# A change to a kernel

A Trainium2 kernel in raw Bass. Each change is traced through the code before it is run; then its result is given, and at the end why.

## The inputs

From the reference program:

~~~python
kernel_name = 'mk_macaron_d2_jaxref_r8_ab7d76'
~~~

The reference program's inputs, by name, type and shape:

~~~text
L0_attn_x: float32 [4, 1024, 256]
L0_attn_Wq: float32 [256, 256]
L0_attn_bq: float32 [256]
L0_attn_Wk: float32 [256, 256]
L0_attn_bk: float32 [256]
L0_attn_Wv: float32 [256, 256]
L0_attn_bv: float32 [256]
L0_attn_Wo: float32 [256, 256]
L0_attn_bo: float32 [256]
L0_ffn_w_router: float32 [256, 16]
L0_ffn_we1: float32 [16, 256, 128]
L0_ffn_we3: float32 [16, 256, 128]
L0_ffn_we2: float32 [16, 128, 256]
L0_ffn_ws1: float32 [256, 512]
L0_ffn_ws3: float32 [256, 512]
L0_ffn_ws2: float32 [512, 256]
L1_attn_Wq: float32 [256, 256]
L1_attn_Wk: float32 [256, 256]
L1_attn_Wv: float32 [256, 256]
L1_attn_Wp: float32 [256, 256]
L1_ffn_lut: float32 [16]
L1_ffn_gate_idx: int32 [688, 256]
L1_ffn_up_idx: int32 [688, 256]
L1_ffn_down_idx: int32 [256, 688]
~~~

## The kernel

This version passes the check below. Parts that the changes do not touch are left out, as marked.

~~~python
import concourse.bass as bass
from concourse import mybir
from contextlib import ExitStack
import itertools
ALU = mybir.AluOpType
ACT = mybir.ActivationFunctionType
AX = mybir.AxisListType
F32 = mybir.dt.float32
F32R = mybir.dt.float32r
BF16 = mybir.dt.bfloat16
I32 = mybir.dt.int32
P = 128
TOK = 4096
D = 256
KD = D // P
TILE = 512
SUB = TILE // P
TILES = TOK // TILE
# ... lines 19 to 21 left out
def wait_alone(engine, sem, value, passed):
    engine.wait_ge(sem, value)
    engine.sem_inc(passed, 1)
HEADS = 16
HD = D // HEADS
SEQ = 1024
BATCH = TOK // SEQ
QT = SEQ // P
VW = 32
BIG = -1e30
QUAD = P // VW
QUADS = HEADS // QUAD
SPLIT = 3
# ... lines 35 to 66 left out
def project_phase(nc, name, x_in, w_qkv, b_qkv, q_dram, k_dram, v_sb, consts, combine=None, lookup=None):
# ... lines 68 to 71 left out
    NQ = 4 * TILES
    with ExitStack() as ctx:
        def sb(n, shape, dt=F32):
            return ctx.enter_context(nc.sbuf_tensor(f"{name}_{n}", shape, dt))
# ... lines 76 to 78 left out
        def sem(n):
            sems.append(ctx.enter_context(nc.semaphore(f"{name}_{n}")))
            return sems[-1]
        w_raw = sb("w_raw", [P, 3, KD, D])
        w_hi = sb("w_hi", [P, 3, KD, D], F32R)
        w_lo = sb("w_lo", [P, 3, KD, D], F32R)
# ... lines 85 to 96 left out
        if biased:
            b_col = sb("b_col", [P, 4])
# ... lines 99 to 108 left out
        b_loaded = sem("b_loaded")
        w_hi_ready = sem("w_hi_ready")
# ... lines 111 to 169 left out
        v_v = v_sb[:, :].rearrange("p (b h k w) -> p b h k w", b=BATCH, h=HEADS, k=QT)
        def x_complete(engine, t):
            engine.wait_ge(x_loaded[t % RX], 16 * (t // RX + 1))
            if combine:
# ... lines 174 to 179 stand in the diff
                def load_x(t):
                    if t >= RX:
                        if combine:
                            sp.wait_ge(x_stored[t % RX], 16 * (t // RX))
                        sp.wait_ge(xn_ready, t - RX + 1)
                    sp.dma_start(x_sb[:, t % RX, :, :], x_in_v[t, :, :, :]).then_inc(x_loaded[t % RX], 16)
# ... lines 186 to 205 left out
                load_x(0)
                for n, w in enumerate(w_qkv):
                    sp.dma_start(w_raw[:, n, :, :], w.rearrange("(k p) o -> p k o", p=P)).then_inc(w_loaded, 16)
                if lookup:
                    sp.dma_start(lut_row[:, :], lut.rearrange("(a n) -> a n", a=1).to_broadcast([P, LUT])).then_inc(lut_loaded, 16)
                    load_idx(0)
                for t in range(1, RX):
# ... lines 213 to 220 stand in the diff
                    for c in range(1, CHUNKS - 1):
                        load_idx(c)
                for t in range(TILES):
# ... lines 224 to 228 left out
                    for m in range(4):
                        dram = (q_dram, k_dram)[m // 2]
                        rows = slice((m % 2) * P, (m % 2 + 1) * P)
                        sp.wait_ge(parts_ready, t * 4 + m + 1)
                        sp.dma_start(dram[t // 2, :, rows, (t % 2) * TILE:(t % 2 + 1) * TILE].rearrange("l r t -> r l t"),
# ... lines 234 to 247 left out
            def _(pool):
                def rstd_of(n):
# ... lines 250 to 258 left out
                    pool.tensor_tensor(shift[:, b, :], minus[:, :], rstd[:, b, :], ALU.mult).then_inc(shift_ready, 1)
# ... lines 260 to 272 left out
                pool.memset(pads[:, :, HD:VW], 0.0).then_inc(ones_ready, 1)
                pool.wait_ge(ones_ready, 1)
                pool.memset(pads[:, :, HD], 1.0).then_inc(ones_ready, 1)
                pool.wait_ge(ones_ready, 2)
            @block.tensor
            def _(pe):
# ... lines 279 to 290 left out
                def project(t, m):
                    if t:
                        pe.wait_ge(rest_ready, (t - 1) * 4 + m + 1)
                    n, cols = m // 2, slice((m % 2) * P, (m % 2 + 1) * P)
                    pairs = []
# ... lines 296 to 298 left out
                    chain(qk_ps[:, m, :], pairs).then_inc(qk_full, 1)
                def values(t, half):
                    if t:
                        pe.wait_ge(v_ready, (t - 1) * 2 + half + 1)
                    for s in range(2):
                        toks = slice((2 * half + s) * P, (2 * half + s + 1) * P)
                        pairs = []
# ... lines 306 to 353 left out
            def _(act):
# ... lines 355 to 363 left out
                def second(t, m):
                    act.wait_ge(rest_ready, 4 * t + m + 1)
                    act.activation(parts[:, t % 2, m, 1, :], rest[:, m % 2, :], ACT.Copy).then_inc(second_ready, 1)
# ... lines 367 to 372 left out
                def normalise(n):
                    act.wait_ge(shift_ready, n + 1)
                    if n >= 2:
                        act.wait_ge(t_full, KD * (n - 2) + KD)
                    for s in range(SUB):
                        last = act.activation(xn[:, n % 2, s, :], x_sb[:, n % RX, s, :], ACT.Identity, bias=shift[:, n % 2, s:s + 1],
                                              scale=rstd[:, n % 2, s:s + 1])
                    last.then_inc(xn_ready, 1)
                def x_hi(n, kd):
                    act.wait_ge(t_full, KD * n + kd + 1)
                    act.activation(xT_hi[:, n % 2, kd, :], t_ps[:, (KD * n + kd) % TB, :], ACT.Copy).then_inc(xh_ready, 1)
                def read_idx(c):
                    act.wait_ge(idx_loaded[idx_slot(c)], 48 if c == CHUNKS - 1 else 48 * (c + 1))
                    act.activation(idx_b[:, c * 3 * D:(c + 1) * 3 * D], idx_int[:, idx_slot(c), :], ACT.Copy).then_inc(idx_ready, 1)
                def copy_found(piece):
                    act.wait_ge(mask_used, (piece + 1) * LUT)
                    if piece >= 2:
                        act.wait_ge(found_stored[piece % 2], 16 * (piece // 2))
# ... lines 391 to 399 stand in the diff
                        read_idx(c)
                    copy_found(0)
                normalise(0)
# ... lines 403 to 406 left out
                if not combine:
                    normalise(1)
# ... lines 409 to 434 left out
            def _(dve):
# ... lines 436 to 438 left out
                def find_moments(n):
# ... lines 440 to 450 left out
                    dve.tensor_scalar(minus[:, :], moments[:, :, 0], -1.0, None, ALU.mult).then_inc(minus_ready, 1)
                def x_lo(n, kd):
                    dve.wait_ge(xh_ready, KD * n + kd + 1)
                    dve.tensor_tensor(xT_lo[:, n % 2, kd, :], t_ps[:, (KD * n + kd) % TB, :], xT_hi[:, n % 2, kd, :].bitcast(F32),
                                      ALU.subtract).then_inc(t_free, 1)
                def take_first(t, m):
# ... lines 457 to 460 left out
                    if biased:
                        dve.scalar_tensor_tensor(out=rest[:, m % 2, :], in0=qk_ps[:, m, :], scalar=b_col[:, m:m + 1], in1=one,
                                                 op0=ALU.add, op1=ALU.subtract).then_inc(rest_ready, 1)
                    else:
                        dve.tensor_tensor(rest[:, m % 2, :], qk_ps[:, m, :], one, ALU.subtract).then_inc(rest_ready, 1)
# ... lines 466 to 481 left out
                if lookup:
# ... lines 483 to 485 left out
                    for l in range(1, SPLIT):
                        dve.wait_ge(lut_step, 2 * l - 1)
                        dve.tensor_tensor(lut_rest[:, l - 1, :], lut_rest[:, l - 2, :] if l > 1 else lut_row[:, :], lut_part[:, l - 1, :],
                                          ALU.subtract).then_inc(lut_step, 1)
                        dve.wait_ge(lut_step, 2 * l)
                        dve.tensor_copy(lut_part[:, l, :], lut_rest[:, l - 1, :]).then_inc(lut_step, 1)
                    dve.wait_ge(lut_step, 2 * SPLIT - 1)
                    for k in range(0, LUT, 4):
                        wide = [P, 4, SPLIT, P]
                        dve.tensor_tensor(diag[:, k:k + 4, :, :], identb[:, :].unsqueeze(1).unsqueeze(1).to_broadcast(wide),
                                          lut_part[:, :, k:k + 4].rearrange("p l k -> p k l").unsqueeze(3).to_broadcast(wide),
# ... lines 497 to 503 stand in the diff
                        for quarter in range(4):
                            masks(half, quarter)
# ... lines 506 to 508 left out
                if biased:
                    dve.memset(ones[:, :].bitcast(F32), 1.0)
                    dve.wait_ge(bv_hi_ready, 1)
                    dve.tensor_tensor(bv_parts[:, 1, :], bv_row[:, :], bv_parts[:, 0, :].bitcast(F32), ALU.subtract)\
# ... lines 513 to 568 left out
def score_banks(quads, banks):
    last = [0] * banks
    units, turns = [], []
    at = use = 0
    def place(width):
        nonlocal at, use
        if at + width > banks:
            at = 0
# ... lines 577 to 579 left out
        at = (at + width) % banks
# ... lines 581 to 589 left out
INVERT_AFTER = (15, 19)
ROUND_AFTER = {3: 0, 15: 1, 40: 2}
PROJECT_AFTER = {17: 0, 23: 1, 29: 2, 35: 3, 41: 4}
def heads_phase(nc, name, q_dram, k_dram, v_sb, o_dram, inv_dram, x_in, x_out, w_o, b_o, consts):
    identb = consts["identb"]
    R = 3
    NQ = BATCH * QUADS
    UNITS = QUAD * QT
    PIECES = QUAD * len(STEPS)
    S = len(STEPS)
    NB = 3
# ... lines 601 to 607 stand in the diff
    scale = float(HD) ** -0.5
# ... lines 609 to 616 stand in the diff
        return TURN_AT[m][1] + 1
    def quad_over(n):
        return unit_over(UNITS * (n + 1) - 1)
    def masks_until(G):
        n, s = divmod(G, S)
        return n * len(DIAGONAL) + sum(d <= s for d in DIAGONAL)
    with ExitStack() as ctx:
        def sb(n, shape, dt=F32):
            return ctx.enter_context(nc.sbuf_tensor(f"{name}_{n}", shape, dt))
# ... lines 626 to 628 left out
        def sem(n):
            sems.append(ctx.enter_context(nc.semaphore(f"{name}_{n}")))
            return sems[-1]
        q_st = sb("q_st", [P, R, QUAD, SEQ], BF16)
        k_st = sb("k_st", [P, R, QUAD, SEQ], BF16)
        row_max = sb("row_max", [P, 2, UNITS])
        max_rest = sb("max_rest", [P, 2, UNITS])
        max_parts = sb("max_parts", [P, 2, SPLIT * UNITS], BF16)
        turned = sb("turned", [P, 2, P], BF16)
        causal = sb("causal", [P, SEQ], BF16)
        masked_s = sb("masked_s", [P, 4, SEQ], BF16)
        probs = sb("probs", [P, NR, QUAD, TILE])
        oT = sb("oT", [P, 2, TILE])
        w_raw = sb("w_raw", [P, KD, D])
        w_hi = sb("w_hi", [P, KD, D], F32R)
# ... lines 644 to 651 stand in the diff
        s_ps = ps("s_ps", [P, SB, TILE])
        st_ps = ps("st_ps", [P, NB, TILE])
        o_ps = ps("o_ps", [P, OB, TILE])
        stack_loaded = [sem(f"stack_loaded{r}") for r in range(R)]
        neg_loaded = [sem(f"neg_loaded{r}") for r in range(2)]
        o_stored = [sem(f"o_stored{r}") for r in range(2)]
# ... lines 658 to 668 left out
        o_free = sem("o_free")
        w_loaded = sem("w_loaded")
# ... lines 671 to 681 stand in the diff
        lo_ready = sem("lo_ready")
        x_loaded = [sem(f"x_loaded{t}") for t in range(TILES)]
# ... lines 684 to 690 left out
        def rows_of(t):
            batches = BATCH - 1
            b, half = divmod(t, HALVES)
            at = (b % batches * HEADS * QT * VW) + (HALVES * (b // batches) + half) * KD * TILE
            return v_sb[:, at:at + KD * TILE].rearrange("p (k t) -> p k t", k=KD)
        def x_of(t):
            if t < RX or t == TILES - 1:
                return x_sb[:, t % (TILES - 1), :, :]
# ... lines 699 to 722 stand in the diff
                    sp.dma_start(o_dram[b, quad, :, half * TILE:(half + 1) * TILE], oT[:, half, :]).then_inc(o_stored[half], 16)
                def put_max(m):
# ... lines 725 to 752 stand in the diff
                    sp.dma_start(x_of(t), x_in_v[t, :, :, :]).then_inc(x_loaded[t], 16)
                def store_x(t):
                    sp.wait_ge(y_free, 2 * t + 2)
                    sp.dma_start(x_out_v[t, :, :, :], x_of(t)).then_inc(x_stored if t else x0_stored, 16)
                def output_ahead(n):
                    b, quad = divmod(n, QUADS)
# ... lines 759 to 774 stand in the diff
                if biased:
                    sp.dma_start(b_row[:, :], b_o.rearrange("(a d) -> a d", a=1).to_broadcast([P, D])).then_inc(b_loaded, 16)
                load(2)
                put_max(0)
                for n in range(NQ):
                    if 1 <= n < NQ - 2:
# ... lines 781 to 785 left out
                    if n + 1 < NQ:
                        put_max(n + 1)
                    if n == 0:
# ... lines 789 to 807 stand in the diff
                def split_max(m):
                    p = m % 2
                    part = [max_parts[:, p, l * UNITS:(l + 1) * UNITS] for l in range(SPLIT)]
# ... lines 811 to 815 left out
                    pool.tensor_tensor(max_rest[:, p, :], row_max[:, p, :], part[0], ALU.subtract).then_inc(part_step, 1)
# ... lines 817 to 819 left out
                    pool.tensor_tensor(part[2], max_rest[:, p, :], part[1], ALU.subtract).then_inc(parts_ready, 1)
                def mask(n, s):
                    G = n * S + s
                    pool.wait_ge(exp_done, QUAD * (G + 1))
                    d = probs[:, G % NR, :, 0:P]
                    pool.affine_select(out=d, in_=d, compare_op=ALU.is_ge, fill=0.0, base=0, pattern=[[0, QUAD], [1, P]],
# ... lines 826 to 828 left out
                pool.affine_select(out=causal[:, SEQ - P:], in_=causal[:, SEQ - P:], compare_op=ALU.is_ge, fill=BIG, base=0,
                                   pattern=[[-1, P]], channel_multiplier=1).then_inc(causal_ready, 1)
                pool.wait_ge(causal_ready, 1)
# ... lines 832 to 840 stand in the diff
                    if t == 0:
                        pool.wait_ge(b_loaded, 16)
                    pool.wait_ge(x_loaded[t], 16)
                    xs = x_of(t)
                    pool.tensor_tensor(xs, xs, b_row[:, :].unsqueeze(1).to_broadcast([P, SUB, D]), ALU.add).then_inc(xb_ready, 1)
                split_max(0)
                for n in range(NQ):
                    b, quad = divmod(n, QUADS)
                    for s in DIAGONAL:
                        if s == SUB * 2 and n + 1 < NQ:
# ... lines 851 to 859 left out
            def _(pe):
                def unit(g):
# ... lines 862 to 864 left out
                    if k == 0:
                        pe.wait_ge(stack_loaded[r], LOAD * (n // R + 1))
# ... lines 867 to 875 left out
                def turn_max(m):
                    at, _, over = TURN_AT[m]
# ... lines 878 to 881 left out
                def scores_t(n, s, h):
# ... lines 883 to 887 left out
                    pe.matmul(st_ps[:, v % NB, 0:w], k_st[0:ROWS, n % R, h, j * P:(j + 1) * P],
                              q_st[0:ROWS, n % R, h, first:first + w], start=True, stop=True).then_inc(st_full, 1)
                def times_v(G):
# ... lines 891 to 898 left out
                    else:
                        pe.wait_ge(exp_done, QUAD * (G + 1))
                    for h in range(QUAD):
                        at = ((n * QUAD + h) * QT + j) * VW
                        last = pe.matmul(o_ps[h * VW:(h + 1) * VW, use % OB, TILE - w:TILE], v_sb[:, at:at + VW],
                                         probs[:, G % NR, h, 0:w], start=(j == 0), stop=(s in (SUB - 1, S - 1)))
                    last.then_inc(pv_done, 1)
                def project(u):
                    t, half = divmod(u, 2)
# ... lines 908 to 924 stand in the diff
                pe.wait_ge(ones_ready, 1)
                for n in range(NQ):
                    pe.wait_ge(neg_loaded[n % 2], 16 * (n // 2 + 1))
                    due = 0
                    for s in range(S):
                        for h in range(QUAD):
                            scores_t(n, s, h)
                            p = s * QUAD + h
                            while due < PACE[p]:
                                g = (n + 1) * UNITS + LEAD + due
                                if g < NQ * UNITS:
# ... lines 936 to 941 left out
                            if n == NQ - 1 and p in PROJECT_AFTER:
                                project(PROJECT_AFTER[p])
                for G in range((NQ - 1) * S + max(VALUES_AFTER.values()) + 1, NQ * S):
# ... lines 945 to 948 left out
            def _(act):
                def copy_out(n, half):
                    act.wait_ge(pv_done, n * S + (SUB if half == 0 else S))
# ... lines 952 to 962 stand in the diff
                    for s, (half, j) in enumerate(STEPS):
                        G = n * S + s
# ... lines 965 to 967 left out
                        for h in range(QUAD):
                            v = G * QUAD + h
# ... lines 970 to 972 left out
                            if s * QUAD + h == COPY_AFTER[0] and n > 0:
                                copy_out(n - 1, 1)
# ... lines 975 to 985 stand in the diff
                    at = TURN_AT[m][0]
                    dve.wait_ge(s_full, turn_over(m))
# ... lines 988 to 1007 stand in the diff
                        dve.wait_ge(xb_ready, t + 1)
                    else:
                        dve.wait_ge(x_loaded[t], 16)
                    for half in range(2):
                        u = 2 * t + half
                        dve.wait_ge(y_full, u + 1)
                        xs = x_of(t)[:, 2 * half:2 * half + 2, :]
                        dve.tensor_tensor(xs, xs, s_ps[:, u % SB, :].rearrange("p (s d) -> p s d", s=2), ALU.add).then_inc(y_free, 1)
                s_banks = s_ps[:, :, :].rearrange("p b t -> p (b t)")
                dve.wait_ge(causal_ready, 1)
                for g in range(NQ * UNITS):
                    n, k = divmod(g, UNITS)
                    h, i = k // QT, QUERY_ORDER[k % QT]
                    (at, use, _), w = UNIT_AT[g], (i + 1) * P
# ... lines 1022 to 1024 left out
                    dve.tensor_tensor_reduce(out=masked_s[:, use % 4, 0:w], in0=s_banks[:, at * TILE:at * TILE + w], in1=causal[:, SEQ - w:SEQ],
# ... lines 1026 to 1028 left out
                        copy_turn(n - 1)
                    b, quad = divmod(n, QUADS)
                    if n == 2 and k == 0:
# ... lines 1032 to 1050 stand in the diff
            def _(sp):
                for s in sems:
                    sp.sem_clear(s)
def make_constants(nc, ctx):
    def sb(n, shape, dt=F32):
        return ctx.enter_context(nc.sbuf_tensor(n, shape, dt))
# ... lines 1057 to 1075 left out
def route_phase(nc, name, x_in, x_mid, xs_dram, slot_dram, w_router, experts, shared, w_hi, w_lo, rows_at, cw_at, tiles, consts, soft):
# ... lines 1077 to 1079 left out
    NC = ws1.shape[1] // P
    HB = 2
    RX = 4
    RAW = 3
# ... lines 1084 to 1089 left out
    with ExitStack() as ctx:
        def sb(n, shape, dt=F32):
            return ctx.enter_context(nc.sbuf_tensor(f"{name}_{n}", shape, dt))
# ... lines 1093 to 1095 left out
        def sem(n):
            sems.append(ctx.enter_context(nc.semaphore(f"{name}_{n}")))
            return sems[-1]
        s_hi = sb("s_hi", [P, NC, 3 * D], F32R)
        s_lo = sb("s_lo", [P, NC, 3 * D], F32R)
        w_raw = sb("w_raw", [P, RAW, 3 * D])
# ... lines 1102 to 1142 left out
        count = sb("count", [P, E])
# ... lines 1144 to 1164 left out
        w_hi_ready = sem("w_hi_ready")
# ... lines 1166 to 1207 left out
        def weight_parts(c, raw):
            gate_up = raw[:, 0:2 * D].rearrange("p (k m h) -> p m k h", k=KD, m=2)
            if c < NC:
                cols = slice(c * P, (c + 1) * P)
# ... lines 1212 to 1221 left out
        with nc.Block() as block:
            @block.sync
            def _(sp):
                def load_x(n):
                    if n >= RX:
                        sp.wait_ge(x_stored[n % RX], 16 * (n // RX))
                    sp.dma_start(x_sb[:, n % RX, :, :], x_in_v[n, :, :, :]).then_inc(x_loaded[n % RX], 16)
# ... lines 1229 to 1256 left out
                for k in range(2):
                    sp.dma_start(slot_dram[k, :].rearrange("(c p) -> p c", p=P), slot_tab[:, k, :],
                                 allow_slow_non_contiguous=True).then_inc(slots_stored, 16)
# ... lines 1260 to 1309 left out
            def _(pe):
# ... lines 1311 to 1322 left out
                def logits(n):
# ... lines 1324 to 1326 left out
                    for s in range(SUB):
                        toks = slice(s * P, (s + 1) * P)
                        pairs = [(part[:, n % 2, kd, toks], wr[:, kd, :, :].rearrange("p l e -> p (l e)"))
# ... lines 1330 to 1332 left out
                def ranks(n):
                    pe.wait_ge(chosen_ready, n + 1)
                    for s in range(SUB):
                        pairs = [(earlier[:, :], chosen[:, n % 2, s, :]), (ones[:, :], carry[:, n % 2, :])]
# ... lines 1337 to 1339 left out
                def gate_up(g):
# ... lines 1341 to 1347 left out
                    for m, (out, full) in enumerate(((g_ps, g_full), (u_ps, u_full))):
                        pairs = []
                        for kd in range(KD):
                            cols = slice((2 * kd + m) * P, (2 * kd + m + 1) * P)
                            pairs += [(s_hi[:, c, cols], xT_hi[:, t % 2, kd, :]), (s_hi[:, c, cols], xT_lo[:, t % 2, kd, :]),
                                      (s_lo[:, c, cols], xT_hi[:, t % 2, kd, :])]
                        chain(out[:, g % 2, :], pairs, True, True).then_inc(full, 1)
                def down(g):
# ... lines 1356 to 1360 left out
                    for m in range(KD):
                        cols = slice(2 * D + m * P, 2 * D + (m + 1) * P)
# ... lines 1363 to 1401 left out
            def _(act):
                def split_hi(c):
                    act.wait_ge(raw_loaded[c % RAW], raw_full(c))
                    act.activation(split_of(c)[0], w_raw[:, c % RAW, :], ACT.Copy).then_inc(w_hi_ready, 1)
# ... lines 1406 to 1445 left out
            def _(dve):
# ... lines 1447 to 1457 left out
                def normalise(n):
                    dve.wait_ge(rstd_ready, n + 1)
                    if n >= RX:
                        dve.wait_ge(scattered[n % RX], SCATTERED * (n // RX))
                    for s in range(SUB):
                        last = dve.tensor_scalar(xn[:, n % RX, s, :], x_sb[:, n % RX, s, :], moments[:, s, 0:1], rstd[:, s:s + 1],
                                                 ALU.subtract, ALU.mult)
                    last.then_inc(xn_ready, 1)
# ... lines 1466 to 1504 left out
                def locate(n):
                    b = n % 2
                    rows = slice(n * SUB, (n + 1) * SUB)
# ... lines 1508 to 1650 left out
def expert_phase(nc, name, xs_dram, ys_dram, slot_dram, w_hi, w_lo, rows_at, tiles, consts, soft):
# ... lines 1652 to 1655 left out
    RH = 3
    PE_ENGINE, SP_ENGINE = mybir.EngineType.PE, mybir.EngineType.SP
    with ExitStack() as ctx:
        def sb(n, shape, dt=F32):
            return ctx.enter_context(nc.sbuf_tensor(f"{name}_{n}", shape, dt))
# ... lines 1661 to 1663 left out
        def sem(n):
            sems.append(ctx.enter_context(nc.semaphore(f"{name}_{n}")))
            return sems[-1]
# ... lines 1667 to 1697 left out
        with nc.Block() as block:
            @block.sync
            def _(sp):
                for s in range(SLOTS):
                    if s % BATCHED == 0:
                        _, rows = nc.values_load_multi_w_load_instructions(
# ... lines 1704 to 1843 left out
def moe_phase(nc, name, x_in, x_mid, xs_dram, ys_dram, slot_dram, rows_at, cw_at, w_router, we1, we3, we2, ws1, ws3, ws2, consts, soft):
    with nc.sbuf_tensor(f"{name}_tiles", [P, E], F32) as tiles:
        with nc.sbuf_tensor(f"{name}_w_hi", [P, E, 3 * D], F32R) as w_hi:
            with nc.sbuf_tensor(f"{name}_w_lo", [P, E, 3 * D], F32R) as w_lo:
# ... lines 1848 to 1850 left out
def lut_phase(nc, name, x_in, x_out, w_dram, inter, consts, combine=None):
    ident, eps, neg_half = consts["ident"], consts["eps"], consts["neg_half"]
    NC = -(-inter // P)
# ... lines 1854 to 1857 left out
    RAW = 3
# ... lines 1859 to 1863 left out
        def sb(n, shape, dt=F32):
            return ctx.enter_context(nc.sbuf_tensor(f"{name}_{n}", shape, dt))
# ... lines 1866 to 1868 left out
        def sem(n):
            sems.append(ctx.enter_context(nc.semaphore(f"{name}_{n}")))
            return sems[-1]
        w_hi = sb("w_hi", [P, NC, 3 * D], F32R)
        w_lo = sb("w_lo", [P, NC, 3 * D], F32R)
        w_raw = sb("w_raw", [P, NC, 3 * D])
# ... lines 1875 to 1896 left out
        w_hi_ready = sem("w_hi_ready")
# ... lines 1898 to 1925 left out
        def rows_of(c):
            return slice(0, P) if c < FULL else lower
# ... lines 1928 to 1930 left out
                def load_x(n):
                    if n >= RX:
                        sp.wait_ge(x_stored[n % RX], 16 * (n // RX))
                    sp.dma_start(x_sb[:, n % RX, :, :], x_in_v[n, :, :, :]).then_inc(x_loaded[n % RX], 16)
# ... lines 1935 to 2044 left out
                def normalise(n):
                    act.wait_ge(shift_ready, n + 1)
                    if n >= 2:
                        act.wait_ge(t_full, TURN["x", n - 2, 1] + 1)
                    for s in range(SUB):
                        last = act.activation(xn[:, n % 2, s, :], x_sb[:, n % RX, s, :], ACT.Identity, bias=shift[:, n % 2, s:s + 1],
                                              scale=rstd[:, n % 2, s:s + 1])
                    last.then_inc(xn_ready, 1)
# ... lines 2053 to 2182 left out
def attention_phase(nc, name, x_in, x_out, q_dram, k_dram, o_dram, inv_dram, w_qkv, b_qkv, w_o, b_o, consts, combine=None, lookup=None):
    with nc.sbuf_tensor(f"{name}_v_sb", [P, BATCH * HEADS * QT * VW], F32) as v_sb:
        project_phase(nc, f"{name}_proj", x_in, w_qkv, b_qkv, q_dram, k_dram, v_sb, consts, combine, lookup)
        heads_phase(nc, f"{name}_heads", q_dram, k_dram, v_sb, o_dram, inv_dram, combine[0] if combine else x_in, x_out, w_o, b_o, consts)
def macaron(nc, t, out):
# ... lines 2188 to 2193 left out
    q_dram = dram("q_dram", [BATCH, SPLIT, D, SEQ], BF16)
    k_dram = dram("k_dram", [BATCH, SPLIT, D, SEQ], BF16)
    o_dram = dram("o_dram", [BATCH, QUADS, P, SEQ])
    inv_dram = dram("inv_dram", [TILES, HEADS, TILE])
# ... lines 2198 to 2203 left out
    with ExitStack() as ctx:
# ... lines 2205 to 2208 left out
        rows_at = ctx.enter_context(nc.sbuf_tensor("rows_at", [P, TILES * SUB, TOP_K], I32))
# ... lines 2210 to 2233 left out
        name, _, turned = entry.partition(" ")
# ... lines 2235 to 2246 left out
~~~

## The check

Each version is built for the chip and then run in the instruction-level simulator with its race detector on. The run must end, and the outputs must be finite and agree with the reference within bounds. A version can fail by a data race, a semaphore race, a deadlock, NaN or inf, wrong values, a read of memory that it has not written, or a refusal by the build. The simulator fills memory that was never written with NaN and refuses most reads of bytes that still belong to an earlier tile. The race detector takes semaphore waits and drains, with what follows from them, as order. Queue order serves between TensorE's matmuls and transposes, except in the row-tile case below; on another engine it does not order a compute instruction's write after an earlier compute instruction's read, whatever the distance. It also counts as data races, when nothing orders them, two engines on one PSUM bank and 32-partition quadrant, reads included; two matmuls from different row tiles of one tiling mode into one bank and quadrant; and two Pool instructions in which different Q7 cores both read or both write the same 16 partitions, the cores being counted from each operand's start partition. A wait on an engine's compute instruction covers its earlier compute instructions. Most reads of SBUF or PSUM bytes last written under another tensor's name are refused, padding included.

## Change 1, to the kernel above

~~~diff
--- before.py
+++ after.py
@@ -174,6 +174,10 @@
                 engine.wait_ge(y_used, SUB * (t + 1))
         def idx_slot(c):
             return 1 if c == CHUNKS - 1 else 0
+        def in_order(w, n):
+            return w[:, n, :, :].rearrange("p k (m d h) -> p (k m) d h", d=HD, h=HEADS // KD) if n < 2 else w[:, n, :, :]
+        def by_dim(w, n):
+            return w[:, n, :, :].rearrange("p k (m h d) -> p (k m) d h", d=HD, h=HEADS // KD) if n < 2 else w[:, n, :, :]
         with nc.Block() as block:
             @block.sync
             def _(sp):
@@ -213,8 +217,9 @@
                     load_x(t)
                 if biased:
                     for n in range(2):
-                        sp.dma_start(b_col[:, 2 * n:2 * n + 2], b_qkv[n].rearrange("(m p) -> p m", p=P),
-                                     allow_slow_non_contiguous=True).then_inc(b_loaded, 16)
+                        for m in range(KD):
+                            some = b_qkv[n][m * P:(m + 1) * P].rearrange("(h d) -> d h", d=HD)
+                            sp.dma_start(b_col[:, 2 * n + m:2 * n + m + 1], some, allow_slow_non_contiguous=True).then_inc(b_loaded, 16)
                     sp.dma_start(bv_row[:, :], b_qkv[2].rearrange("(a d) -> a d", a=1)).then_inc(b_loaded, 16)
                 if lookup:
                     load_idx(CHUNKS - 1)
@@ -391,9 +396,9 @@
                     act.activation(found[:, piece % 2, :], w_ps[:, :], ACT.Copy).then_inc(found_ready, 1)
                 for n in range(3):
                     act.wait_ge(w_loaded, 48)
-                    act.activation(w_hi[:, n, :, :], w_raw[:, n, :, :], ACT.Copy).then_inc(w_hi_ready, 1)
+                    act.activation(in_order(w_hi, n), by_dim(w_raw, n), ACT.Copy).then_inc(w_hi_ready, 1)
                 if biased:
-                    act.wait_ge(b_loaded, 48)
+                    act.wait_ge(b_loaded, 80)
                     act.activation(bv_parts[:, 0, :], bv_row[:, :], ACT.Copy).then_inc(bv_hi_ready, 1)
                 if lookup:
                     for c in range(CHUNKS):
@@ -497,7 +502,7 @@
                                           ALU.mult).then_inc(diag_ready, 1)
                 for n in range(3):
                     dve.wait_ge(w_hi_ready, n + 1)
-                    dve.tensor_tensor(w_lo[:, n, :, :], w_raw[:, n, :, :], w_hi[:, n, :, :].bitcast(F32), ALU.subtract)\
+                    dve.tensor_tensor(in_order(w_lo, n), by_dim(w_raw, n), in_order(w_hi, n).bitcast(F32), ALU.subtract)\
                         .then_inc(w_ready, 1)
                 for half in range(2):
                     if lookup:
@@ -601,7 +606,7 @@
     NR = 4
     DEPTH = 6 * HD
     ROWS = DEPTH + SPLIT
-    LOAD = 12 * 16
+    LOAD = 2 * SPLIT * 16
     SB, OB = 4, 1
     UNIT_AT, TURN_AT = score_banks(NQ, SB)
     DIAGONAL = [s for s, (half, j) in enumerate(STEPS) if j * P >= half * TILE]
@@ -609,8 +614,9 @@
     biased = b_o is not None
     RB, RX, RS = 2, 3, 4
     HALVES = SEQ // TILE
-    SUMS = P // HEADS
+    SUMS = P * KD // HEADS
     EARLY = TILES - HALVES
+    LATE = [(EARLY, 0), (EARLY + 1, 0), (EARLY, 1), (EARLY + 1, 1)]
     def unit_over(g):
         return UNIT_AT[g][1] + 1
     def turn_over(m):
@@ -644,8 +650,8 @@
         w_lo = sb("w_lo", [P, KD, D], F32R)
         b_row = sb("b_row", [P, D])
         x_sb = sb("x_sb", [P, RX, SUB, D])
-        sums = sb("sums", [P, RS, TILE // SUMS])
-        inv = sb("inv", [P, RS, TILE // SUMS])
+        sums = sb("sums", [P, RS, KD, TILE // SUMS])
+        inv = sb("inv", [P, RS, KD, TILE // SUMS])
         inv_all = sb("inv_all", [P, RB, KD, TILE])
         rows_hi = sb("rows_hi", [P, 2, KD, TILE], F32R)
         rows_lo = sb("rows_lo", [P, 2, KD, TILE], F32R)
@@ -671,11 +677,11 @@
         b_loaded = sem("b_loaded")
         w_hi_ready = sem("w_hi_ready")
         w_ready = sem("w_ready")
-        rows_loaded = [sem(f"rows_loaded{r}") for r in range(2)]
-        sums_loaded = [sem(f"sums_loaded{r}") for r in range(2)]
+        rows_loaded = [[sem(f"rows_loaded{r}_{kd}") for kd in range(KD)] for r in range(RS)]
+        sums_loaded = [[sem(f"sums_loaded{r}_{kd}") for kd in range(KD)] for r in range(RS)]
         inv_ready = sem("inv_ready")
-        inv_stored = [sem(f"inv_stored{r}") for r in range(2)]
-        inv_loaded = [sem(f"inv_loaded{r}") for r in range(RB)]
+        inv_stored = [[sem(f"inv_stored{r}_{kd}") for kd in range(KD)] for r in range(2)]
+        inv_loaded = [[sem(f"inv_loaded{r}_{kd}") for kd in range(KD)] for r in range(RB)]
         early_ready = sem("early_ready")
         late_ready = sem("late_ready")
         hi_ready = sem("hi_ready")
@@ -699,24 +705,37 @@
             b, half = divmod(t - RX, HALVES)
             at = (b + 1) * HEADS * QT * VW + (HALVES + half) * KD * TILE
             return v_sb[:, at:at + SUB * D].rearrange("p (s d) -> p s d", s=SUB)
-        def rows_complete(engine, t):
+        def rows_complete(engine, t, kd):
             if t < EARLY:
-                engine.wait_ge(early_ready, KD * t + KD)
+                engine.wait_ge(early_ready, KD * t + kd + 1)
             else:
-                engine.wait_ge(late_ready, KD * (t - EARLY) + KD)
+                engine.wait_ge(late_ready, LATE.index((t, kd)) + 1)
+        def inverted(t, kd):
+            return KD * t + kd + 1 if t < EARLY else KD * EARLY + LATE.index((t, kd)) + 1
+        def put_inverses(engine, t, kd):
+            engine.wait_ge(inv_ready, inverted(t, kd))
+            some = inv_dram[t, kd * HEADS // KD:(kd + 1) * HEADS // KD, :]
+            engine.dma_start(some.rearrange("h (a c) -> (h a) c", a=SUMS), inv[:, t % RS, kd, :]).then_inc(inv_stored[t % 2][kd], 16)
+        def spread_inverses(engine, t, kd):
+            engine.wait_ge(inv_stored[t % 2][kd], 16 * (t // 2 + 1))
+            if t >= RB:
+                rows_complete(engine, t - RB, KD - 1)
+            some = inv_dram[t, kd * HEADS // KD:(kd + 1) * HEADS // KD, :]
+            engine.dma_start(inv_all[:, t % RB, kd, :], some.unsqueeze(1).to_broadcast([HEADS // KD, HD, TILE]))\
+                  .then_inc(inv_loaded[t % RB][kd], 16)
         with nc.Block() as block:
             @block.sync
             def _(sp):
                 def load(n):
                     b, quad = divmod(n, QUADS)
                     r = n % R
-                    rows = slice(quad * QUAD * HD, (quad + 1) * QUAD * HD)
-                    q_v = [q_dram[b, l, rows, :].rearrange("(h d) t -> d h t", d=HD) for l in range(SPLIT)]
-                    k_v = [k_dram[b, l, rows, :].rearrange("(h d) t -> d h t", d=HD) for l in range(SPLIT)]
-                    for at, (ql, kl) in enumerate(((0, 0), (1, 0), (2, 0), (0, 1), (1, 1), (0, 2))):
-                        to = slice(at * HD, (at + 1) * HD)
-                        sp.dma_start(q_st[to, r, :, :], q_v[ql]).then_inc(stack_loaded[r], 16)
-                        sp.dma_start(k_st[to, r, :, :], k_v[kl]).then_inc(stack_loaded[r], 16)
+                    rows = slice(quad // 2 * P, (quad // 2 + 1) * P)
+                    q_v, k_v = (x[b, :, rows, :].rearrange("l (d q h) t -> l d q (h t)", d=HD, h=QUAD)[:, :, quad % 2, :] for x in (q_dram, k_dram))
+                    for l in range(SPLIT):
+                        at, count = sum(SPLIT - m for m in range(l)), SPLIT - l
+                        to = slice(at * HD, (at + count) * HD)
+                        sp.dma_start(q_st[to, r, :, :], q_v[0:count]).then_inc(stack_loaded[r], 16)
+                        sp.dma_start(k_st[to, r, :, :], k_v[l:l + 1].to_broadcast([count, HD, QUAD * SEQ])).then_inc(stack_loaded[r], 16)
                 def store(n, half):
                     b, quad = divmod(n, QUADS)
                     sp.wait_ge(o_free, 2 * n + half + 1)
@@ -725,28 +744,15 @@
                     sp.wait_ge(s_free, turn_over(m))
                     sp.dma_start(q_st[DEPTH:ROWS, m % R, :, :].rearrange("l h t -> l (h t)"),
                                  turned[0:SPLIT * UNITS, m % 2, :]).then_inc(neg_loaded[m % 2], 16)
-                def load_rows(t):
+                def load_rows(t, kd):
                     b, half = divmod(t, HALVES)
-                    sp.wait_ge(o_stored[half], 16 * QUADS * (b + 1))
+                    sp.wait_ge(o_stored[half], 16 * (QUADS * b + QUADS // KD * (kd + 1)))
                     cols = slice(half * TILE, (half + 1) * TILE)
-                    heads = o_dram[b, :, :, cols].rearrange("c (h w) t -> (c h) w t", w=VW)
                     if t >= RS:
-                        sp.wait_ge(inv_ready, t - RS + 1)
-                    sp.dma_start(sums[:, t % RS, :], heads[:, HD, :].rearrange("h (a c) -> h a c", a=SUMS)).then_inc(sums_loaded[t % 2], 16)
-                    for kd in range(KD):
-                        some = o_dram[b, 2 * kd:2 * kd + 2, :, cols].rearrange("c (h w) t -> (c h) w t", w=VW)
-                        sp.dma_start(rows_of(t)[:, kd, :], some[:, 0:HD, :]).then_inc(rows_loaded[t % 2], 16)
-                def store_inv(t):
-                    sp.wait_ge(inv_ready, t + 1)
-                    sp.dma_start(inv_dram[t, :, :].rearrange("h (a c) -> (h a) c", a=SUMS), inv[:, t % RS, :]).then_inc(inv_stored[t % 2], 16)
-                def load_inv(t):
-                    sp.wait_ge(inv_stored[t % 2], 16 * (t // 2 + 1))
-                    if t >= RB:
-                        rows_complete(sp, t - RB)
-                    for kd in range(KD):
-                        some = inv_dram[t, kd * HEADS // KD:(kd + 1) * HEADS // KD, :]
-                        sp.dma_start(inv_all[:, t % RB, kd, :], some.unsqueeze(1).to_broadcast([HEADS // KD, HD, TILE]))\
-                            .then_inc(inv_loaded[t % RB], 16)
+                        sp.wait_ge(inv_ready, inverted(t - RS, kd))
+                    some = o_dram[b, 2 * kd:2 * kd + 2, :, cols].rearrange("c (h w) t -> (c h) w t", w=VW)
+                    sp.dma_start(sums[:, t % RS, kd, :], some[:, HD, :].rearrange("h (a c) -> h a c", a=SUMS)).then_inc(sums_loaded[t % RS][kd], 16)
+                    sp.dma_start(rows_of(t)[:, kd, :], some[:, 0:HD, :]).then_inc(rows_loaded[t % RS][kd], 16)
                 def load_x(t):
                     if t == TILES - 1:
                         sp.wait_ge(x0_stored, 16)
@@ -759,16 +765,22 @@
                     t = (b - 1) * HALVES
                     if b > 0:
                         if quad == 0:
-                            load_rows(t)
-                            load_rows(t + 1)
+                            for kd in range(KD):
+                                load_rows(t, kd)
+                                load_rows(t + 1, kd)
                             if b > 1:
                                 load_x(RX + t - HALVES)
                                 load_x(RX + t - HALVES + 1)
                         elif quad == 1:
-                            store_inv(t)
-                            store_inv(t + 1)
-                            load_inv(t)
-                            load_inv(t + 1)
+                            for u in (t, t + 1):
+                                for kd in range(KD):
+                                    put_inverses(sp, u, kd)
+                            for u in (t, t + 1):
+                                for kd in range(KD):
+                                    spread_inverses(sp, u, kd)
+                    if n == NQ - 2:
+                        load_rows(EARLY, 0)
+                        load_rows(EARLY + 1, 0)
                 load(0)
                 load(1)
                 sp.dma_start(w_raw[:, :, :], w_o.rearrange("(k p) o -> p k o", p=P)).then_inc(w_loaded, 16)
@@ -789,19 +801,18 @@
                         for t in range(RX):
                             load_x(t)
                     output_ahead(n)
-                load_rows(EARLY)
+                    if n == NQ - 1:
+                        for t in (EARLY, EARLY + 1):
+                            put_inverses(sp, t, 0)
+                        for t in (EARLY, EARLY + 1):
+                            spread_inverses(sp, t, 0)
+                load_rows(EARLY, 1)
                 store_x(0)
-                store_inv(EARLY)
-                load_inv(EARLY)
+                load_x(TILES - 1)
                 store(NQ - 1, 1)
-                load_rows(EARLY + 1)
+                load_rows(EARLY + 1, 1)
                 for t in range(1, TILES):
                     store_x(t)
-                    if t == 1:
-                        load_x(TILES - 1)
-                    elif t == 2:
-                        store_inv(EARLY + 1)
-                        load_inv(EARLY + 1)
                 sp.wait_ge(x_stored, 16 * (TILES - 1))
             @block.gpsimd
             def _(pool):
@@ -832,9 +843,8 @@
                 pool.memset(k_st[DEPTH:ROWS, :, :, :], -1.0).then_inc(ones_ready, 1)
                 pool.wait_ge(ones_ready, 1)
                 def normalise(t, kd):
-                    if kd == 0:
-                        pool.wait_ge(rows_loaded[t % 2], 16 * KD * (t // 2 + 1))
-                        pool.wait_ge(inv_loaded[t % RB], 16 * KD * (t // RB + 1))
+                    pool.wait_ge(rows_loaded[t % RS][kd], 16 * (t // RS + 1))
+                    pool.wait_ge(inv_loaded[t % RB][kd], 16 * (t // RB + 1))
                     rows = rows_of(t)[:, kd, :]
                     pool.tensor_tensor(rows, rows, inv_all[:, t % RB, kd, :], ALU.mult).then_inc(early_ready, 1)
                 def add_bias(t):
@@ -908,17 +918,19 @@
                     if u == 0:
                         pe.wait_ge(w_ready, 1)
                         pe.wait_ge(s_free, turn_over(NQ - 1))
-                    pe.wait_ge(lo_ready, t + 1)
+                    pe.wait_ge(lo_ready, KD * t + (1 if t == TILES - 1 else KD))
                     if u >= SB:
                         pe.wait_ge(y_free, u - SB + 1)
                     for s in range(2):
                         toks = slice((2 * half + s) * P, (2 * half + s + 1) * P)
-                        pairs = []
                         for kd in range(KD):
-                            pairs += [(rows_hi[:, t % 2, kd, toks], w_hi[:, kd, :]), (rows_hi[:, t % 2, kd, toks], w_lo[:, kd, :]),
-                                      (rows_lo[:, t % 2, kd, toks], w_hi[:, kd, :])]
-                        for n, (a, b) in enumerate(pairs):
-                            last = pe.matmul(s_ps[:, u % SB, s * D:(s + 1) * D], a, b, start=(n == 0), stop=(n == len(pairs) - 1))
+                            if t == TILES - 1 and kd == 1:
+                                pe.wait_ge(lo_ready, KD * TILES)
+                            pairs = [(rows_hi[:, t % 2, kd, toks], w_hi[:, kd, :]), (rows_hi[:, t % 2, kd, toks], w_lo[:, kd, :]),
+                                     (rows_lo[:, t % 2, kd, toks], w_hi[:, kd, :])]
+                            for n, (a, b) in enumerate(pairs):
+                                last = pe.matmul(s_ps[:, u % SB, s * D:(s + 1) * D], a, b, start=(kd == 0 and n == 0),
+                                                 stop=(kd == KD - 1 and n == len(pairs) - 1))
                     last.then_inc(y_full, 1)
                 for g in range(UNITS + LEAD):
                     unit(g)
@@ -952,11 +964,11 @@
                     if n > 0:
                         act.wait_ge(o_stored[half], 16 * n)
                     act.activation(oT[:, half, :], o_ps[:, (2 * n + half) % OB, :], ACT.Copy).then_inc(o_free, 1)
-                def round_rows(t):
+                def round_rows(t, kd):
                     if t >= 2:
                         act.wait_ge(y_full, 2 * t - 2)
-                    rows_complete(act, t)
-                    act.activation(rows_hi[:, t % 2, :, :], rows_of(t), ACT.Copy).then_inc(hi_ready, 1)
+                    rows_complete(act, t, kd)
+                    act.activation(rows_hi[:, t % 2, kd, :], rows_of(t)[:, kd, :], ACT.Copy).then_inc(hi_ready, 1)
                 act.wait_ge(w_loaded, 16)
                 act.activation(w_hi[:, :, :], w_raw[:, :, :], ACT.Copy).then_inc(w_hi_ready, 1)
                 for n in range(NQ):
@@ -975,11 +987,19 @@
                             if s * QUAD + h == COPY_AFTER[1]:
                                 copy_out(n, 0)
                             if n == NQ - 1 and s * QUAD + h in ROUND_AFTER:
-                                round_rows(ROUND_AFTER[s * QUAD + h])
-                round_rows(len(ROUND_AFTER))
+                                for kd in range(KD):
+                                    round_rows(ROUND_AFTER[s * QUAD + h], kd)
                 copy_out(NQ - 1, 1)
-                for t in range(len(ROUND_AFTER) + 1, TILES):
-                    round_rows(t)
+                for t in range(len(ROUND_AFTER), TILES - 1):
+                    if t == EARLY - 2:
+                        put_inverses(act, EARLY, 1)
+                        spread_inverses(act, EARLY, 1)
+                    for kd in range(KD):
+                        round_rows(t, kd)
+                round_rows(TILES - 1, 0)
+                put_inverses(act, TILES - 1, 1)
+                spread_inverses(act, TILES - 1, 1)
+                round_rows(TILES - 1, 1)
             @block.vector
             def _(dve):
                 def copy_turn(m):
@@ -988,20 +1008,19 @@
                     if m >= 2:
                         dve.wait_ge(neg_loaded[m % 2], 16 * (m // 2))
                     dve.tensor_copy(turned[0:SPLIT * UNITS, m % 2, :], s_ps[0:SPLIT * UNITS, at, 0:P]).then_inc(s_free, 1)
-                def invert(t):
-                    dve.wait_ge(sums_loaded[t % 2], 16 * (t // 2 + 1))
+                def invert(t, kd):
+                    dve.wait_ge(sums_loaded[t % RS][kd], 16 * (t // RS + 1))
                     if t >= RS:
-                        dve.wait_ge(inv_stored[t % 2], 16 * ((t - RS) // 2 + 1))
-                    dve.reciprocal(inv[:, t % RS, :], sums[:, t % RS, :]).then_inc(inv_ready, 1)
-                def normalise(t):
-                    dve.wait_ge(rows_loaded[t % 2], 16 * KD * (t // 2 + 1))
-                    dve.wait_ge(inv_loaded[t % RB], 16 * KD * (t // RB + 1))
-                    for kd in range(KD):
-                        rows = rows_of(t)[:, kd, :]
-                        dve.tensor_tensor(rows, rows, inv_all[:, t % RB, kd, :], ALU.mult).then_inc(late_ready, 1)
-                def split(t):
-                    dve.wait_ge(hi_ready, t + 1)
-                    dve.tensor_tensor(rows_lo[:, t % 2, :, :], rows_of(t), rows_hi[:, t % 2, :, :].bitcast(F32),
+                        dve.wait_ge(inv_stored[t % 2][kd], 16 * ((t - RS) // 2 + 1))
+                    dve.reciprocal(inv[:, t % RS, kd, :], sums[:, t % RS, kd, :]).then_inc(inv_ready, 1)
+                def normalise(t, kd):
+                    dve.wait_ge(rows_loaded[t % RS][kd], 16 * (t // RS + 1))
+                    dve.wait_ge(inv_loaded[t % RB][kd], 16 * (t // RB + 1))
+                    rows = rows_of(t)[:, kd, :]
+                    dve.tensor_tensor(rows, rows, inv_all[:, t % RB, kd, :], ALU.mult).then_inc(late_ready, 1)
+                def split(t, kd):
+                    dve.wait_ge(hi_ready, KD * t + kd + 1)
+                    dve.tensor_tensor(rows_lo[:, t % 2, kd, :], rows_of(t)[:, kd, :], rows_hi[:, t % 2, kd, :].bitcast(F32),
                                       ALU.subtract).then_inc(lo_ready, 1)
                 def add_output(t):
                     if biased:
@@ -1032,19 +1051,30 @@
                         dve.wait_ge(w_hi_ready, 1)
                         dve.tensor_tensor(w_lo[:, :, :], w_raw[:, :, :], w_hi[:, :, :].bitcast(F32), ALU.subtract).then_inc(w_ready, 1)
                     if b > 0 and quad == 2 and k in INVERT_AFTER:
-                        invert((b - 1) * HALVES + INVERT_AFTER.index(k))
+                        for kd in range(KD):
+                            invert((b - 1) * HALVES + INVERT_AFTER.index(k), kd)
                 copy_turn(NQ - 1)
+                invert(EARLY, 0)
+                invert(EARLY + 1, 0)
                 for t in range(TILES):
-                    split(t)
-                    if t > 0:
+                    if t == TILES - 1:
+                        split(t, 0)
                         add_output(t - 1)
+                        normalise(t, 1)
+                        split(t, 1)
+                    else:
+                        for kd in range(KD):
+                            split(t, kd)
+                        if t > 0:
+                            add_output(t - 1)
                     if t == 1:
-                        invert(EARLY)
-                    elif t == 3:
-                        normalise(EARLY)
-                        invert(EARLY + 1)
-                    elif t == 5:
-                        normalise(EARLY + 1)
+                        invert(EARLY, 1)
+                    elif t == 2:
+                        normalise(EARLY, 0)
+                        normalise(EARLY + 1, 0)
+                    elif t == 4:
+                        normalise(EARLY, 1)
+                        invert(EARLY + 1, 1)
                 add_output(TILES - 1)
         with nc.Block() as block:
             @block.sync
~~~

### Trace

1. The diff, hunk by hunk.
 - project_phase helpers: `in_order`, `by_dim` are views of `w_raw`, `w_hi`, `w_lo`.
 - Bias loads: four `b_col` DMAs instead of two; `b_loaded` wait 48 becomes 80.
 - Weight split on ACT and DVE goes through the views.
 - heads_phase constants: `LOAD`, `SUMS`, `LATE`; `sums`/`inv` gain a KD axis; four semaphore families become [slot][kd].
 - `rows_complete`, `inverted`, `put_inverses`, `spread_inverses` are new or changed.
 - `load(n)`: six wider DMAs into `q_st`/`k_st`.
 - `load_rows`, `output_ahead` and the SP tail go per kd; `load_x(TILES - 1)` moves earlier.
 - Pool `normalise`, PE `project`, ACT `round_rows` and tail (now issuing DMAs), DVE `invert`/`normalise`/`split` and tail go per kd.

2. Weight views. KD=2, D=256, HD=16, h=8, so m=2. `by_dim` has free dims 4, 16, 8 with steps 128, 1, 16; `in_order` has the same dims, contiguous. Column m*128+d*8+h of `w_hi` gets raw column m*128+h*16+d. Are three free dims legal on DVE? The `diag` write already uses [P, 4, SPLIT, P], and the Trainium skill (the page on DVE scalar operands) describes the two-tensor layout as three 3-D patterns. The permutation stays inside each 128-column block, so `cols` in `project` is unaffected; n=2 (values) is untouched. `w_lo` uses the same order on both sides.

3. Bias. `"(h d) -> d h"` yields [16, 8] in order d*8+h, filling 128 partitions of `b_col` column 2n+m: the same permutation, in the column that goes with `qk_ps[:, m, :]`. The differing shapes match the existing `inv_all` copy from [8,16,512]. Increments: 4+1=5 DMAs, 80. Does DVE read `b_col` without its own wait? DVE waits `bv_hi_ready`, which ACT raises after `wait_ge(b_loaded, 80)`. Any hidden direct wait on `b_loaded` is left out.

4. `load(n)`. Rows of a 128-block are d*8+q*4+h; `"l (d q h) t -> l d q (h t)"` with q = quad % 2 selects heads quad*4+h, in [3,16,4096]. Targets: l=0 gives 0:48 (q 0,1,2 by k 0); l=1 gives 48:80 (q 0,1 by k 1); l=2 gives 80:96 (q 0 by k 2). This is the old list of six pairs in the old order. DEPTH=96 is filled exactly, and rows 96 to 98 stay with `put_max` and the memset. Six DMAs make 96 = `LOAD`. A source that repeats is allowed by the Trainium skill's DMA page.

5. Shapes of sums. SUMS=16, TILE//SUMS=32; `some[:, HD, :]` is [8,512], viewed [8,16,32], into [128,32]. `put_inverses` stores [128,32] to eight heads of `inv_dram`. Total size per slot remains 64 floats.

6. `load_rows(t, kd)` wait. It asks 16*(4b+2(kd+1)) and reads quads 2kd and 2kd+1, so stores through n=4b+2kd+1 are counted; `copy_out` waits `o_stored` 16n, so stores of one half do not overlap. Could the kd=0 load overwrite live v? t=4, kd=0 writes v_sb 8192 to 8703, the values of n=8; the wait counts n=9's first-half copy, which follows all of n=8's `pv_done`. t=5 writes n=9's region after n=9's second half. t=6 and 7 lie at 2048 to 4095 in batch 0, long finished. Closed.

7. Early inverse counts. DVE runs invert(t,0), invert(t,1), so `inv_ready` is 2t+kd+1 = `inverted`. Late DVE order is (6,0),(7,0),(6,1) at t=1,(7,1) at t=4: 13, 14, 15, 16, matching LATE. `late_ready` order is (6,0),(7,0) at t=2, (6,1) at t=4, (7,1) at t=7: matches LATE too.

8. Slot reuse. `sums_loaded` and `rows_loaded` are indexed t%4, wanting 16 then 32. Is the second `rows_loaded` increment ordered after Pool's first wait? For t=4 on SP at n=12, `spread_inverses` for t=2 and 3 at n=9 waited `rows_complete` of t=0 and 1. For t=6 at n=14 the spreads of 4 and 5 at n=13 waited t=2 and 3. `inv_loaded[t%2][kd]` wants 16*(t//2+1), and each spread follows the multiply of t-2. `inv_stored[0][1]` passes from SP (48 at t=4) to ACT (64 at t=6): ACT waits `inv_ready` 15, which follows sums that SP loaded after its own wait at 48. DVE's reuse wait for t=6 is 32, t=2's store. No two increments compete.

9. SP at n=14 and 15. `load_rows(6,0)` needs 14 first-half stores and `inv_ready` 5; `load_rows(7,0)` needs 14 second-half stores and 7. `put_max(15)` stands before `output_ahead(14)`, so DVE's `copy_turn(15)` comes first and `invert(6,0)` finds its sums. The store lines 781 to 785 are left out, but the passing `load_rows(1)` at n=4 needed the second-half store of n=3 by that point, so store(13,1) fits by n=14.

10. A cycle in the last head group? PE `project(4)` at p=41 needs `lo_ready` 6, hence DVE past `invert(EARLY, 1)`, hence SP past store(15,0), `spread_inverses(sp, 7, 0)` and `rows_complete(5, 1)`, i.e. `early_ready` 12 from Pool. This is new: SP now needs Pool before that load. The cycle closes only if Pool's multiply of t=5 follows the mask of step 10 or 11 of n=15. Pool's call sites (851 to 859) are left out; the inverses were spread at n=13, two groups earlier, so an early site is possible, but no printed line settles it. Otherwise copy_out(15,0) was already required by the old `invert(EARLY)`.

11. The tail. ACT: copy_out(15,1), round 3, then put/spread (6,1) on `inv_ready` 15 (DVE t=1), round 4, 5, 6. DVE t=4 needs hi 10, then `normalise(6,1)` needs ACT's spread, already issued; `invert(7,1)` needs `load_rows(7,1)`, after store(15,1), which needs copy_out(15,1). Round (6,1) wants `late_ready` 3, given at t=4. Round (7,0) wants 2 and y_full 12; put (7,1) wants 16, given at t=4. DVE t=7: split(7,0) at hi 15, add_output(6) needs y_full 14, with projects 12 and 13 at lo 14; then `normalise(7,1)`, ACT rounds, `split(7,1)` at hi 16. PE in project(14) waits lo 16 between kd chains; DVE does not need PE for that. No cycle.

12. `project` groups: start at kd=0, n=0, stop at the last; s=0 closes before s=1 starts in the bank, same order as before. Bank 2 for u=14 waits y_free 11, so u=10 was read. `rows_hi` reuse waits y_full 2t-2; `rows_lo` inherits it through `hi_ready`. DVE `split(7,1)` reads what DVE `normalise(7,1)` wrote, ordered by late_ready, ACT, hi_ready.

13. `load_x(7)` follows store_x(0) and waits `x0_stored`; slot 0 is free. It now precedes store(15,1), and needs only add_output(0), done at DVE t=1.

14. Forecast: the riskiest new access is the kd-split tail for t=7, closed by the LATE order and the `lo_ready` wait in `project`. The remaining doubt is step 10's Pool site. No fault is certain from the printed lines, so a pass is expected.

Verdict before the run: it passes the check (chance of passing: 80 in 100).

### Result

The version passed the check.

## Why change 1 passed

A near version failed with a semaphore race:

~~~text
SemaphoreRace: DVE (I-24390) waits for semaphore $167 attn0_heads_sums_loaded0 >= 16, which can be met by SP (I-17240) (incremented it to 16) and also by SP (I-17246) (incremented it to 32): on hardware the wait may pass after either.
~~~

From that version to this one (the hunks that bear on the fault; 3 others are left out):

~~~diff
--- before.py
+++ after.py
@@ -678,9 +678,9 @@
         w_hi_ready = sem("w_hi_ready")
         w_ready = sem("w_ready")
-        rows_loaded = [sem(f"rows_loaded{r}") for r in range(2)]
-        sums_loaded = [sem(f"sums_loaded{r}") for r in range(2)]
+        rows_loaded = [[sem(f"rows_loaded{r}_{kd}") for kd in range(KD)] for r in range(RS)]
+        sums_loaded = [[sem(f"sums_loaded{r}_{kd}") for kd in range(KD)] for r in range(RS)]
         inv_ready = sem("inv_ready")
-        inv_stored = [sem(f"inv_stored{r}") for r in range(2)]
-        inv_loaded = [sem(f"inv_loaded{r}") for r in range(RB)]
+        inv_stored = [[sem(f"inv_stored{r}_{kd}") for kd in range(KD)] for r in range(2)]
+        inv_loaded = [[sem(f"inv_loaded{r}_{kd}") for kd in range(KD)] for r in range(RB)]
         early_ready = sem("early_ready")
         late_ready = sem("late_ready")
@@ -752,6 +752,6 @@
                         sp.wait_ge(inv_ready, inverted(t - RS, kd))
                     some = o_dram[b, 2 * kd:2 * kd + 2, :, cols].rearrange("c (h w) t -> (c h) w t", w=VW)
-                    sp.dma_start(sums[:, t % RS, kd, :], some[:, HD, :].rearrange("h (a c) -> h a c", a=SUMS)).then_inc(sums_loaded[t % 2], 16)
-                    sp.dma_start(rows_of(t)[:, kd, :], some[:, 0:HD, :]).then_inc(rows_loaded[t % 2], 16)
+                    sp.dma_start(sums[:, t % RS, kd, :], some[:, HD, :].rearrange("h (a c) -> h a c", a=SUMS)).then_inc(sums_loaded[t % RS][kd], 16)
+                    sp.dma_start(rows_of(t)[:, kd, :], some[:, 0:HD, :]).then_inc(rows_loaded[t % RS][kd], 16)
                 def load_x(t):
                     if t == TILES - 1:
@@ -1011,11 +1010,11 @@
                     dve.tensor_copy(turned[0:SPLIT * UNITS, m % 2, :], s_ps[0:SPLIT * UNITS, at, 0:P]).then_inc(s_free, 1)
                 def invert(t, kd):
-                    dve.wait_ge(sums_loaded[t % 2], 16 * (KD * (t // 2) + kd + 1))
+                    dve.wait_ge(sums_loaded[t % RS][kd], 16 * (t // RS + 1))
                     if t >= RS:
-                        dve.wait_ge(inv_stored[t % 2], 16 * (KD * ((t - RS) // 2) + kd + 1))
+                        dve.wait_ge(inv_stored[t % 2][kd], 16 * ((t - RS) // 2 + 1))
                     dve.reciprocal(inv[:, t % RS, kd, :], sums[:, t % RS, kd, :]).then_inc(inv_ready, 1)
                 def normalise(t, kd):
-                    dve.wait_ge(rows_loaded[t % 2], 16 * (KD * (t // 2) + kd + 1))
-                    dve.wait_ge(inv_loaded[t % RB], 16 * (KD * (t // RB) + kd + 1))
+                    dve.wait_ge(rows_loaded[t % RS][kd], 16 * (t // RS + 1))
+                    dve.wait_ge(inv_loaded[t % RB][kd], 16 * (t // RB + 1))
                     rows = rows_of(t)[:, kd, :]
                     dve.tensor_tensor(rows, rows, inv_all[:, t % RB, kd, :], ALU.mult).then_inc(late_ready, 1)
~~~

The easiest place to break was the split of each sums load into two DMAs. At `quad == 0`, SP issues `load_rows(t, 0)`, `load_rows(t + 1, 0)`, `load_rows(t, 1)` and `load_rows(t + 1, 1)` with no wait for DVE's use of the first half between the two for t. The near version sent both halves to `sums_loaded[t % 2]`, and DVE waited `16 * (KD * (t // 2) + kd + 1)`. For t=0 the halves bring the semaphore to 16 and 32, which fits the message: I-17240 and I-17246 are likely `load_rows(0, 0)` and `load_rows(0, 1)`.

The rule is in the message, and the Trainium skill's DMA page gives the chip's reason: DMAs in flight on one semaphore can fill each other's count, so 16 does not prove that the first landed.

`sums_loaded[t % RS][kd]` gives each half its own semaphore. Reuse four tiles later is ordered by `sp.wait_ge(inv_ready, inverted(t - RS, kd))`: t=4, kd=0 waits for 1, which DVE raises only after its wait at 16.

The kernel before the change shared by `t % 2` safely because it issued one sums DMA per tile, and `store_inv(t)` waited `inv_ready` before the load of t+2. Behaviour on a chip: not run.

The trace in hindsight. Step 8 decided it: it traced slot reuse and the hand-over of `inv_stored[0][1]` from SP to ACT, and those counts (48, 64, 32, `inv_ready` 15) recount correctly. It did not spell out the pair that the near version raced on, the kd=0 and kd=1 sums loads of one tile, nor the `inv_ready` wait that orders sums reuse; step 14 named the t=7 tail as riskiest instead.

Step 10 rested on left-out Pool call sites; the pass settles that `early_ready` 12 arrives without a cycle. Step 9 inferred the place of `store(13,1)`, whose lines are left out, from the earlier passing `load_rows(1)`, and step 3 left a possible direct `b_loaded` wait open; the pass settles both in the simulator.

To carry over. When one DMA per tile is split into two issued with neither a consumer's wait nor a wait for the first one's completion between them, check that each half has its own semaphore if a consumer waits for one half alone. Then check what orders each semaphore's next increment after the earlier wait or after the increments that it counted.
